# A change to a kernel

A Trainium2 kernel in raw Bass for eight cores. Each change is traced through the code before it is run; then its result is given, and at the end why.

## The inputs

From the reference program:

~~~python
kernel_name = 'mk_xattn_ffn_d2_seqx_r8_8f30dc'
~~~

The reference program's inputs, by name, type and shape, before any split over the cores:

~~~text
x: float32 [8, 128, 512]
ctx_4096: float32 [8, 128, 512]
mask_Bx1x4096_ff1: float32 [8, 1, 512]
mask_1x1xSxS2_ff0: float32 [1, 1, 128, 128]
L0_xattn_Wq: float32 [64, 128]
L0_xattn_bq: float32 [64]
L0_xattn_Wk: float32 [64, 128]
L0_xattn_bk: float32 [64]
L0_xattn_Wv: float32 [64, 128]
L0_xattn_bv: float32 [64]
L0_xattn_Wo: float32 [128, 64]
L0_xattn_bo: float32 [128]
L0_ffn_w_gate: float32 [1376, 512]
L0_ffn_w_up: float32 [1376, 512]
L0_ffn_w_down: float32 [512, 1376]
L1_xattn_Wq: float32 [4096, 512]
L1_xattn_Wk: float32 [1024, 512]
L1_xattn_Wv: float32 [1024, 512]
L1_xattn_Wo: float32 [512, 4096]
L1_xattn_q_norm_w: float32 [128]
L1_xattn_k_norm_w: float32 [128]
L1_ffn_w12: float32 [1024, 512]
L1_ffn_b12: float32 [1024]
L1_ffn_w3: float32 [512, 512]
L1_ffn_b3: float32 [512]
~~~

## The kernel

This version passes the check below. Parts that the changes do not touch are left out, as marked.

~~~python
from contextlib import ExitStack
import concourse.bass as bass
from concourse import mybir
F32 = mybir.dt.float32
FR = mybir.dt.float32r
ACT = mybir.ActivationFunctionType
ALU = mybir.AluOpType
AX_X = mybir.AxisListType.X
CORES = 8
P = 128
D = 512
KC = D // P
EPS = 1e-5
H0, DH0 = 8, 8
E0 = H0 * DH0
STACK = 32
NPATCH = D // P
MASKED = -1e30
KVH, GROUP, HD = 8, 4, 128
# ... lines 20 to 22 left out
STREAM = (["k0", "k1", "v0", "g0", "u0", "g1", "u1", "d0", "g2", "u2", "d1", "d2", "v1", "q0", "q1"]
# ... lines 24 to 26 left out
WHOLE = ("k0", "k1", "v0", "v1")
# ... lines 28 to 34 left out
DOWN = ["d0", "d1", "d2"]
GATE = ["g0", "g1", "g2"]
UP = ["u0", "u1", "u2"]
# ... lines 38 to 44 stand in the diff
def build(nc, A, out):
    with ExitStack() as ctx:
        def alloc(stack):
            return lambda name, shape, dt=F32: stack.enter_context(nc.sbuf_tensor(name, shape, dt))
        ps = ctx.enter_context(nc.psum_tensor("ps", [P, 8, 512], F32))
        g_ = alloc(ctx)
        stage = g_("stage", [P, STAGES, KC, D])
        x = g_("x", [P, D])
        xn = g_("xn", [P, D])
        hT = g_("hT", [P, KC, P])
        ctxT = g_("ctxT", [P, KC, P])
        ident = g_("ident", [P, P])
        neghalf = g_("neghalf", [P, KVH])
        stats = g_("stats", [P, 2, 6])
# ... lines 59 to 64 stand in the diff
        v = g_("v", [P, KVH, HD])
        ksum = g_("ksum", [P, KVH])
        kvar = g_("kvar", [P, KVH])
        krstd = g_("krstd", [P, KVH])
        norm_w = g_("norm_w", [P, 3])
        ones = g_("ones", [1, P])
        ones_r = g_("ones_r", [1, P], FR)
        with ExitStack() as l0:
            a_ = alloc(l0)
            ctx_nat = a_("ctx_nat", [P, D])
            wst = a_("wst", [P, 4, P])
            stack_col = a_("stack_col", [P, 6])
            q_sel = a_("q_sel", [P, 1])
# ... lines 78 to 100 stand in the diff
            mask1 = a_("mask1", [P, P])
            bias_in = a_("bias_in", [1, 3 * D])
            bias_hi = a_("bias_hi", [1, 3 * D], FR)
            bias_lo = a_("bias_lo", [1, 3 * D], FR)
            silu = a_("silu", [P, 2, D])
            gated = a_("gated", [P, 2, D])
            gT = a_("gT", [P, 2, KC, P])
            q_sq = a_("q_sq", [P, GROUP, HD])
            q_norm = a_("q_norm", [P, 2, GROUP, HD])
            qT = a_("qT", [P, 2, GROUP, P])
            qsum = a_("qsum", [P, GROUP])
            qvar = a_("qvar", [P, GROUP])
            rq = a_("rq", [P, GROUP])
            prob = a_("prob", [P, 2, GROUP, P])
            negmax = a_("negmax", [P, 2, GROUP])
            den = a_("den", [P, 2, GROUP])
            rden = a_("rden", [P, 2, GROUP])
            pT = a_("pT", [P, 2, GROUP, P])
            oT = a_("oT", [P, 2, GROUP, P])
# ... lines 120 to 130 stand in the diff
            s_done masked_ready negmax_ready exp_ready rden_ready pn_ready p_turned pT_ready
            pv_done oT_ready
# ... lines 133 to 148 stand in the diff
            return ps[:, bank:bank + 2, :].rearrange("p a (s n) -> p a s n", n=P)
        def heads(bank, n=GROUP):
            return ps[:, bank].rearrange("p (h d) -> p h d", h=n)
# ... lines 152 to 154 left out
            eng.wait_ge(w_in[slot_of(name)], 16 * (AT[name] // STAGES + 1))
        block = ctx.enter_context(nc.Block())
        @block.sync
# ... lines 158 to 168 stand in the diff
                if c >= STAGES:
                    sp.wait_ge(S["chunk_used"], c - STAGES + 1)
                n, w = PARTS.get(name, KC), WIDTH.get(name, D)
                sp.dma_start(stage[:, slot_of(name), 0:n, :w], A["weights"][c, :, 0:n, :w])\
# ... lines 173 to 175 left out
            for c in range(STAGES, len(STREAM)):
                if STREAM[c] == "q0":
                    sp.wait_ge(S["half0_ready"], 2)
                    sp.dma_start(mask1[:], A["mask1"]).then_inc(S["att_in"], 16)
                    sp.dma_start(bias_in[:], A["bias"]).then_inc(S["att_in"], 16)
                chunk_load(c)
            sp.wait_ge(S["x_ready"], 3)
            sp.dma_start(out, x[:]).then_inc(S["out_written"], 16)
            sp.wait_ge(S["out_written"], 16)
        @block.gpsimd
# ... lines 186 to 219 stand in the diff
            pool.wait_ge(S["kvar_ready"], 1)
            V.tensor_tensor(krstd[:], kvar[:], neghalf[:], ALU.pow).then_inc(S["krstd_ready"], 1)
# ... lines 222 to 228 stand in the diff
                    V.tensor_tensor(rq[:], qvar[:], neghalf[:, 0:GROUP], ALU.pow).then_inc(S["rq_ready"], 1)
                if 1 <= s <= KVH:
                    g = s - 1
                    pool.wait_ge(S["rden_ready"], g + 1)
                    V.tensor_tensor(prob[:, g % 2], prob[:, g % 2],
                                    rden[:, g % 2].unsqueeze(2).broadcast_to([P, GROUP, P]), ALU.mult)\
                     .then_inc(S["pn_ready"], 1)
                if s in BIAS_STEPS:
                    i = BIAS_STEPS.index(s)
                    cols = slice(i * D, (i + 1) * D)
                    pool.wait_ge(S["bias_hi_ready"], i + 1)
                    V.tensor_tensor(bias_lo[:, cols], bias_in[:, cols], bias_hi[:, cols].bitcast(F32), ALU.subtract)\
                     .then_inc(S["bias_lo_ready"], 1)
            ln_power(3)
        @block.scalar
# ... lines 244 to 262 stand in the diff
                copy(dst, heads(KV_BANKS[i])).then_inc(S[("k_copied", "v_copied")[i // 2]], 1)
            def exp0(u):
                act.wait_ge(S["st0_done"], u + 1)
                nc.scalar.activation(pT0[:, u], tiles(ST_BANKS[u]), ACT.Exp, scale=float(DH0) ** -0.5)\
# ... lines 267 to 296 stand in the diff
                    act.wait_ge(S["chunk_used"], used(DOWN[n - 2]))
                m = parts if rows == P else parts - 1
                last = copy(gT[:, n % 2, 0:m], heads(GT_BANK)[:, 0:m])
                if rows < P:
                    last.then_inc(S["gT_ready"], 1)
                    last = copy(gT[:rows, n % 2, m], heads(GT_BANK)[:rows, m])
                last.then_inc(S["gT_ready"], 1)
# ... lines 304 to 311 left out
            for n in range(2):
                act.wait_ge(S["kT_done"], n + 1)
                nc.scalar.activation(kT[:, 4 * n:4 * n + 4], heads(KT_BANKS[n]), ACT.Copy, scale=norm_w[:, 2:3])\
# ... lines 315 to 317 left out
            for s in range(STEPS):
                if 1 <= s <= KVH:
# ... lines 320 to 322 left out
                    copy(qT[:, g % 2], heads(QT_BANK)).then_inc(S["qT_ready"], 1)
                if s < KVH:
                    act.wait_ge(S["chunk_used"], used(f"q{s}"))
                    wait(act, S["qsum_ready"], s)
                    nc.scalar.activation(q_sq[:], heads(s % 2), ACT.Square).then_inc(S["sq_ready"], 1)
                if s in BIAS_STEPS:
                    i = BIAS_STEPS.index(s)
                    cols = slice(i * D, (i + 1) * D)
                    act.wait_ge(S["att_in"], 32)
                    copy(bias_hi[:, cols], bias_in[:, cols]).then_inc(S["bias_hi_ready"], 1)
                    if s == BIAS_STEPS[-1]:
                        copy(ones_r[:], ones[:]).then_inc(S["bias_hi_ready"], 1)
                if 1 <= s <= KVH:
                    act.wait_ge(S["negmax_ready"], g + 1)
                    for h in range(GROUP):
                        e = nc.scalar.activation(prob[:, g % 2, h], prob[:, g % 2, h], ACT.Exp,
                                                 bias=negmax[:, g % 2, h:h + 1], accum_out=den[:, g % 2, h:h + 1])
                    e.then_inc(S["exp_ready"], 1)
                if 2 <= s <= KVH + 1:
# ... lines 342 to 345 left out
                    copy(oT[:, g % 2], heads(OT_BANK)).then_inc(S["oT_ready"], 1)
            ln_evac(3)
            for j in range(2):
                act.wait_ge(*((S["half_done"], 1) if j == 0 else (S["chunk_used"], used("G"))))
                nc.scalar.activation(silu[:, j, :HALF], ps[:, j, :HALF], ACT.Silu).then_inc(S["silu_ready"], 1)
                act.wait_ge(S["g_turned"], NBLK + j + 1)
                copy(gT[:, 0, 2 * j:2 * j + 2], heads(G1T_BANKS[j])[:, 0:2]).then_inc(S["gT_ready"], 1)
# ... lines 353 to 384 stand in the diff
                                stack_col[:, 0:4:2].unsqueeze(2).broadcast_to([P, 2, 2 * P]), ALU.add)\
                 .then_inc(S["k_stack_ready"], 1)
            def max0(u):
                q, half = divmod(u, 2)
# ... lines 389 to 412 stand in the diff
            V.tensor_tensor(v_aug[:, :, :, 0:DH0],
                            ps[:, V0_BANK, 0:NPATCH * E0].rearrange("p (s h e) -> p s h e", s=NPATCH, h=H0),
                            bv0[:].rearrange("p (h e) -> p h e", e=DH0).unsqueeze(1).broadcast_to([P, NPATCH, H0, DH0]),
                            ALU.add).then_inc(S["v0_ready"], 1)
# ... lines 417 to 429 stand in the diff
            mask_gel(1)
            add0(1)
            def gate_up(n, bank, w=D):
# ... lines 433 to 444 stand in the diff
            dve.wait_ge(S["ksum_ready"], 1)
            V.tensor_scalar(kvar[:], ksum[:], 1.0 / HD, EPS, ALU.mult, ALU.add).then_inc(S["kvar_ready"], 1)
# ... lines 447 to 454 stand in the diff
                    dve.wait_ge(S["p_turned"], g + 1)
                    wait(dve, S["pv_done"], g - 1)
                    V.tensor_copy(pT[:, g % 2], heads(PT_BANK)).then_inc(S["pT_ready"], 1)
                if s < KVH:
                    dve.wait_ge(S["sq_ready"], s + 1)
# ... lines 460 to 466 stand in the diff
                    wait(dve, S["p_turned"], g - 1)
                    V.tensor_tensor(prob[:, g % 2], heads(S_BANK), mask1[:].unsqueeze(1).broadcast_to([P, GROUP, P]),
                                    ALU.add).then_inc(S["masked_ready"], 1)
                    dve.wait_ge(S["masked_ready"], g + 1)
                    V.tensor_reduce(negmax[:, g % 2], prob[:, g % 2], AX_X, ALU.max, negate=True)\
                     .then_inc(S["negmax_ready"], 1)
                if s < KVH:
                    dve.wait_ge(S["rq_ready"], s + 1)
                    wait(dve, S["q_turned"], s - 1)
                    V.tensor_tensor(q_norm[:, s % 2], heads(s % 2), rq[:].unsqueeze(2).broadcast_to([P, GROUP, HD]),
                                    ALU.mult).then_inc(S["qnorm_ready"], 1)
                if 1 <= s <= KVH:
# ... lines 479 to 485 stand in the diff
                V.tensor_tensor(gated[:, j, :HALF], ps[:, 2 + j, :HALF], silu[:, j, :HALF], ALU.mult)\
                 .then_inc(S["gated_ready"], 1)
            add_to_x(DOWN_BANK, "D")
        @block.tensor
        def _(pe):
            T = nc.tensor
            def part(name, p, o, src, start, stop, cols=None):
                chunk_in(pe, name)
                w, rows = WIDTH.get(name, D), src.shape[0]
                cols = cols or slice(0, w)
                last = T.matmul(o, src, stage[:rows, slot_of(name), p, cols], start=start, stop=stop)
                if p == PARTS.get(name, KC) - 1 and cols.stop == w:
                    last.then_inc(S["chunk_used"], 1)
                return last
            def kv(name, p):
                i = WHOLE.index(name)
                if p == 0:
# ... lines 503 to 511 stand in the diff
                if p == KC - 1:
                    last.then_inc(S["chunk_used"], 1)
            def turn(bank, src, n=KC, w=P):
                for k in range(n):
                    last = T.transpose(heads(bank)[:, k], src(k), ident[:])
# ... lines 517 to 524 stand in the diff
                                start=True, stop=True)
# ... lines 526 to 549 stand in the diff
                        cols = slice(patch * P, patch * P + P)
                        qs, ks = q_stack[rows, grp, cols], k_stack[rows, grp, cols]
                        last = T.matmul(tiles(bank)[:, a, s], ks if turned else qs, qs if turned else ks,
# ... lines 553 to 641 stand in the diff
                if n:
                    pe.wait_ge(S["gT_ready"], turned_parts(n - 1))
                for k in range(-(-w // P)):
                    cols = min(P, w - k * P)
                    last = T.transpose(heads(GT_BANK)[:cols, k], gated[:, n % 2, k * P:k * P + cols], ident[:])
                last.then_inc(S["g_turned"], 1)
            def down(n, start, stop, w=D):
                pe.wait_ge(S["gT_ready"], turned_parts(n))
                parts = -(-w // P)
                for k in range(parts):
                    rows = min(P, w - k * P)
# ... lines 653 to 660 stand in the diff
            pe.wait_ge(S["v_copied"], 1)
            turn_gated(0)
# ... lines 663 to 670 left out
            for n in range(2):
                turn(KT_BANKS[n], lambda h: k_norm[:, 4 * n + h]).then_inc(S["kT_done"], 1)
            down(2, False, True, LASTW)
            for p in range(3):
                kv("v1", p)
# ... lines 676 to 682 stand in the diff
                        part(f"o{s - 3}", h, ps[:, WO_BANK], oT[:, (s - 3) % 2, h],
                             s == 3 and h == 0, s == STEPS - 1 and h == GROUP - 1)
                if s < KVH:
                    project(f"q{s}", s % 2, range(KC if s == 1 else 2))
                if 1 <= s <= KVH:
# ... lines 688 to 690 left out
                    turn(QT_BANK, lambda h: q_norm[:, g % 2, h]).then_inc(S["q_turned"], 1)
                if s < KVH and s != 1:
                    project(f"q{s}", s % 2, range(2, KC))
                if 2 <= s <= KVH + 1:
# ... lines 695 to 697 left out
                    turn(PT_BANK, lambda h: prob[:, g % 2, h]).then_inc(S["p_turned"], 1)
                if s == STEPS - 1:
                    pe.wait_ge(S["bias_hi_ready"], 4)
                    pe.wait_ge(S["bias_lo_ready"], 3)
                    for bank, cols in ((0, slice(0, HALF)), (1, slice(HALF, D)), (2, slice(D, D + HALF)),
                                       (3, slice(D + HALF, 2 * D)), (DOWN_BANK, slice(2 * D, 3 * D))):
                        o = ps[:, bank, :cols.stop - cols.start]
                        T.matmul(o, ones_r[:], bias_hi[:, cols], start=True, stop=False)
                        T.matmul(o, ones_r[:], bias_lo[:, cols], start=False, stop=False)
# ... lines 707 to 710 left out
                if 1 <= s <= KVH:
# ... lines 712 to 714 left out
                    for h in range(GROUP):
                        last = T.matmul(heads(S_BANK)[:, h], qT[:, g % 2, h], kT[:, g], start=True, stop=True)
                    last.then_inc(S["s_done"], 1)
                if 3 <= s <= KVH:
                    output(range(2))
                if 2 <= s <= KVH + 1:
# ... lines 721 to 725 left out
                    T.matmul(ps[:, OT_BANK], v[:, g], pT[:, g % 2].rearrange("p h n -> p (h n)"), start=True, stop=True)\
                     .then_inc(S["pv_done"], 1)
# ... lines 728 to 736 stand in the diff
                    last.then_inc(S["half_done"], 1)
            def half_turn(j):
                pe.wait_ge(S["gated_ready"], NBLK + j + 1)
                for k in range(2):
                    last = T.transpose(heads(G1T_BANKS[j])[:, k], gated[:, j, k * P:(k + 1) * P], ident[:])
                last.then_inc(S["g_turned"], 1)
            def half_down(j):
                pe.wait_ge(S["gT_ready"], turned_parts(NBLK - 1) + j + 1)
                for k in range(2 * j, 2 * j + 2):
                    part("D", k, ps[:, DOWN_BANK], gT[:, 0, k], False, k == KC - 1)
# ... lines 747 to 754 left out
def kernel(**inputs):
# ... lines 756 to 759 left out
    def stack(w, group, parts):
        o = np.zeros((P,) + w.shape[1:], w.dtype)
        for h in range(4):
            for r in range(parts):
                at = STACK * h + DH0 * r
                o[at:at + DH0] = w[(4 * group + h) * DH0:(4 * group + h + 1) * DH0]
        return o
    wst = np.zeros((P, 4, P), np.float32)
    stack_col = np.zeros((P, 6), np.float32)
    mask_sel = np.zeros((1, P), np.float32)
    for grp in range(2):
# ... lines 771 to 779 left out
    wo0 = np.zeros((P, 2, P), np.float32)
# ... lines 781 to 816 left out
    for b in range(CORES):
        ctx = a["ctx_4096"][b]
# ... lines 819 to 826 left out
    A = {n[3:]: nc.dram_tensor(n, v.shape, mybir.dt.from_np(v.dtype), kind="ExternalInput").ap()
# ... lines 828 to 832 left out
~~~

## The check

Each version is built for the chip and then run in the instruction-level simulator with its race detector on. The run must end, and the outputs must be finite and agree with the reference within bounds. A version can fail by a data race, a semaphore race, a deadlock, NaN or inf, wrong values, a read of memory that it has not written, or a refusal by the build. The simulator fills memory that was never written with NaN and refuses most reads of bytes that still belong to an earlier tile.

## Change 1, to the kernel above

~~~diff
--- before.py
+++ after.py
@@ -38,7 +38,7 @@
 HALF = D // 2
 BIAS_STEPS = (3, 4, 5)
 STEPS = KVH + 3
-FILL = 12
+FILL = 16
 def wait(eng, sem, value):
     if value > 0:
         eng.wait_ge(sem, value)
@@ -59,6 +59,7 @@
         meanvar = g_("meanvar", [P, 2])
         vareps = g_("vareps", [P, 1])
         rstd = g_("rstd", [P, 1])
+        q_eps = g_("q_eps", [P, 1])
         k_raw = g_("k_raw", [P, KVH, HD])
         k_norm = g_("k_norm", [P, KVH, HD])
         kT = g_("kT", [P, KVH, P])
@@ -78,23 +79,25 @@
             q_bias = a_("q_bias", [P, 2])
             wv0 = a_("wv0", [P, E0])
             bv0 = a_("bv0", [P, E0])
-            sel_rows = a_("sel_rows", [2, P + 1])
+            sel_f32 = a_("sel_f32", [2, STACK * 4])
+            sel_rows = a_("sel_rows", [2, STACK * 4], FR)
             mask_row = a_("mask_row", [1, D])
             mask_step = a_("mask_step", [1, D])
-            key_rows = a_("key_rows", [2, D])
+            key_ones = a_("key_ones", [2, D])
+            key_rows = a_("key_rows", [2, D], FR)
             q_stack = a_("q_stack", [P, 2, D])
             k_stack = a_("k_stack", [P, 2, D])
-            v_aug = a_("v_aug", [P, NPATCH, H0, DH0 + 1])
+            v_aug = a_("v_aug", [P, NPATCH, H0, STACK])
             neg_pad = a_("neg_pad", [P, 2, 4, P])
             pT0 = a_("pT0", [P, 4, 2, 4, P])
-            rden0 = a_("rden0", [P, NPATCH, H0])
+            o_raw = a_("o_raw", [P, 2, 4, P])
+            rden0 = a_("rden0", [P, 2, 4 * GROUP])
             o_tile = a_("o_tile", [P, NPATCH, E0])
             gel = a_("gel", [P, 2, P])
             gel_masked = a_("gel_masked", [P, 2, P])
             wo0 = a_("wo0", [P, 2, P])
-            bo0 = a_("bo0", [P, 1])
+            bo_row = a_("bo_row", [1, P])
             mask_g = a_("mask_g", [P, 2, P])
-            mask_b = a_("mask_b", [P, D])
             zeros = a_("zeros", [P, D], mybir.dt.bfloat16)
         with ExitStack() as l1:
             a_ = alloc(l1)
@@ -120,11 +123,11 @@
         names = """x_in wst_in early_in ctxT_in ctx_in value_in late_in att_in out_written
             ident_zero ident_ready const_ready zeros_ready
             chunk_used
-            ln_step ln_rstd xn_ready ln_turned hT_ready
-            sel_zero key_zero wst_ready q_sel_ready q_bias_ready mask_step_ready mask_ready factor_ready
-            k_stack_done q_stack_done k_stack_ready q_stack_ready v0_done v0_ready vaug_ready neg_zero
-            s0_done max0_ready max_done max_ready st0_done exp0_ready pv0_done rden0_ready o0_ready
-            oT0_done gelu_ready gel_ready wo0_done bo_ready xb_ready half0_ready stats_ready x_ready
+            stats_ready mean_ready var_ready ln_rstd xn_ready ln_turned hT_ready q_eps_ready
+            sel_zero sel_built sel_ready ones_built key_ready wst_ready q_sel_ready q_bias_ready mask_step_ready
+            mask_ready factor_ready k_stack_done q_stack_done k_stack_ready q_stack_ready q_max_ready
+            v0_done v0_ready vaug_zero vaug_ready neg_zero s0_done max0_ready max_turned st0_done exp0_ready pv0_done
+            o_raw_ready o_raw_turned rden0_ready o0_ready oT0_done gelu_ready gel_ready wo0_done half0_ready x_ready
             k_copied v_copied ksq_ready ksum_ready kvar_ready krstd_ready knorm_ready kT_done kT_copied
             half_done silu_ready gated_ready g_turned gT_ready
             sq_ready qsum_ready qvar_ready rq_ready qnorm_ready q_turned qT_ready
@@ -133,16 +136,17 @@
             bias_hi_ready bias_lo_ready""".split()
         S = {n: ctx.enter_context(nc.semaphore(n)) for n in names}
         w_in = [ctx.enter_context(nc.semaphore(f"w_in{i}")) for i in range(STAGES)]
-        K0_BANK, Q0_BANK = 4, 6
-        ST_BANKS = 4, 0, 2, 4
-        V0_BANK, PV0_BANK, WO0_BANKS, OT0_BANKS = 3, 6, (1, 4), (2, 3)
-        KV_BANKS = 0, 5, 6, 6
-        LN_BANK, GT_BANK, DOWN_BANK = 4, 6, 7
+        K0_BANK, Q0_BANK, V0_BANK = 4, 6, 3
+        S_BANKS = 0, 2, 4, 2
+        MAX_BANKS = 0, 2
+        ST_BANKS = 0, 4, 2, 0
+        PV0_BANKS, TURN0_BANKS = (4, 2), (5, 3)
+        KV_BANKS = 6, 7, 6, 6
+        LN_BANKS = 4, 5
+        GT_BANK, DOWN_BANK = 6, 7
         KT_BANKS = 4, 5
         G1T_BANKS = 6, 4
         QT_BANK, S_BANK, PT_BANK, OT_BANK, WO_BANK = 2, 3, 4, 5, 6
-        def pv0(q):
-            return ps[:, PV0_BANK + q, 0:2 * H0 * (DH0 + 1)].rearrange("p (a h e) -> p a h e", a=2, h=H0)
         def pair_cols(q):
             return slice(2 * P * q, 2 * P * (q + 1))
         def tiles(bank):
@@ -158,11 +162,11 @@
         def _(sp):
             sp.dma_start(x[:], A["x"]).then_inc(S["x_in"], 16)
             sp.dma_start(wst[:], A["wst"]).then_inc(S["wst_in"], 16)
-            sp.dma_start(stack_col[:], A["stack_col"]).then_inc(S["early_in"], 16)
-            sp.dma_start(mask_row[:], A["mask"]).then_inc(S["early_in"], 16)
-            sp.wait_ge(S["sel_zero"], 1)
-            sp.dma_start(sel_rows[0:1, 0:P], A["mask_sel"]).then_inc(S["early_in"], 16)
-            sp.dma_start(sel_rows[1:2, 1:P + 1], A["mask_sel"]).then_inc(S["early_in"], 16)
+            sp.dma_start(ctx_nat[:], A["ctx"]).then_inc(S["ctx_in"], 16)
+            sp.dma_start(wv0[:], A["wv0"]).then_inc(S["ctx_in"], 16)
+            sp.dma_start(bv0[:], A["bv0"].partition_broadcast(P)).then_inc(S["value_in"], 16)
+            sp.dma_start(norm_w[:, 0:2], A["norm_w"]).then_inc(S["late_in"], 16)
+            sp.dma_start(bo_row[:], A["bo0"].rearrange("d o -> o d")).then_inc(S["late_in"], 16)
             sp.dma_start(ctxT[:], A["ctxT"]).then_inc(S["ctxT_in"], 16)
             def chunk_load(c):
                 name = STREAM[c]
@@ -186,34 +190,31 @@
         def _(pool):
             V = nc.gpsimd
             V.memset(neghalf[:], -0.5).then_inc(S["const_ready"], 1)
-            V.memset(sel_rows[:], 0.0).then_inc(S["sel_zero"], 1)
             V.memset(zeros[:], 0.0).then_inc(S["zeros_ready"], 1)
+            V.memset(key_ones[:], 1.0).then_inc(S["ones_built"], 1)
+            V.memset(sel_f32[:], 0.0).then_inc(S["sel_zero"], 1)
             V.memset(ident[:], 0.0).then_inc(S["ident_zero"], 1)
             V.memset(ones[:], 1.0).then_inc(S["const_ready"], 1)
-            V.memset(v_aug[:], 1.0).then_inc(S["vaug_ready"], 1)
+            V.memset(v_aug[:], 0.0).then_inc(S["vaug_zero"], 1)
+            pool.wait_ge(S["sel_zero"], 1)
+            V.affine_select(out=sel_f32[:].rearrange("p (h c) -> p h c", c=STACK),
+                            in_=sel_f32[:].rearrange("p (h c) -> p h c", c=STACK),
+                            compare_op=ALU.not_equal, fill=1.0, base=-3 * DH0,
+                            pattern=[[0, 4], [1, STACK]], channel_multiplier=-1).then_inc(S["sel_built"], 1)
             pool.wait_ge(S["ident_zero"], 1)
             V.affine_select(out=ident[:], in_=ident[:], compare_op=ALU.not_equal, fill=1.0, base=0,
                             pattern=[[-1, P]], channel_multiplier=1).then_inc(S["ident_ready"], 1)
-            V.memset(key_rows[:], 1.0).then_inc(S["key_zero"], 1)
             def ln_power(i):
-                pool.wait_ge(S["ln_step"], 2 * i + 2)
+                pool.wait_ge(S["var_ready"], i + 1)
                 V.tensor_tensor(rstd[:], vareps[:], neghalf[:, 0:1], ALU.pow).then_inc(S["ln_rstd"], 1)
             pool.wait_ge(S["const_ready"], 2)
             pool.wait_ge(S["wst_in"], 16)
             V.memset(wst[:].rearrange("p m (h c) -> p m h c", c=STACK)[:, 1::2, :, DH0:3 * DH0], 0.0)\
              .then_inc(S["wst_ready"], 1)
             ln_power(0)
-            pool.wait_ge(S["early_in"], 16 * 4)
-            pool.wait_ge(S["key_zero"], 1)
-            V.tensor_scalar(mask_step[:], mask_row[:], 0.0, -MASKED, ALU.is_gt, ALU.mult).then_inc(S["mask_step_ready"], 1)
-            pool.wait_ge(S["mask_step_ready"], 1)
-            V.tensor_scalar(key_rows[0:1, :], mask_step[:], MASKED, None, ALU.add).then_inc(S["mask_ready"], 1)
             V.memset(neg_pad[:], 0.0).then_inc(S["neg_zero"], 1)
-            pool.wait_ge(S["late_in"], 16 * 6)
-            V.tensor_scalar(mask_b[:], mask_b[:], bo0[:], None, ALU.mult).then_inc(S["bo_ready"], 1)
-            pool.wait_ge(S["bo_ready"], 1)
-            pool.wait_ge(S["xn_ready"], 2)
-            V.tensor_tensor(x[:], x[:], mask_b[:], ALU.add).then_inc(S["xb_ready"], 1)
+            pool.wait_ge(S["vaug_zero"], 1)
+            V.memset(v_aug[:, :, :, DH0:DH0 + 1], 1.0).then_inc(S["vaug_ready"], 1)
             ln_power(1)
             pool.wait_ge(S["k_copied"], 2)
             V.tensor_tensor(k_norm[:], k_raw[:], k_raw[:], ALU.mult).then_inc(S["ksq_ready"], 1)
@@ -222,7 +223,6 @@
             pool.wait_ge(S["krstd_ready"], 1)
             V.tensor_tensor(k_norm[:], k_raw[:], krstd[:].unsqueeze(2).broadcast_to([P, KVH, HD]), ALU.mult)\
              .then_inc(S["knorm_ready"], 1)
-            ln_power(2)
             for s in range(STEPS):
                 if s < KVH:
                     pool.wait_ge(S["qvar_ready"], s + 1)
@@ -244,19 +244,21 @@
         def _(act):
             def copy(o, i):
                 return nc.scalar.activation(o, i, ACT.Copy)
-            act.dma_start(ctx_nat[:], A["ctx"]).then_inc(S["ctx_in"], 16)
-            act.dma_start(wv0[:], A["wv0"]).then_inc(S["ctx_in"], 16)
-            act.dma_start(bv0[:], A["bv0"].partition_broadcast(P)).then_inc(S["value_in"], 16)
+            act.dma_start(mask_row[:], A["mask"]).then_inc(S["early_in"], 16)
+            act.dma_start(stack_col[:], A["stack_col"]).then_inc(S["early_in"], 16)
             mask_pairs = A["mask"].rearrange("o (q a n) -> o a q n", q=2, a=2)
-            for dst, src in ((mask_b[:], A["mask"].rearrange("a s -> (a s)").partition_broadcast(P)),
-                             (bo0[:], A["bo0"]), (wo0[:], A["wo0"]), (norm_w[:, 0:2], A["norm_w"]),
-                             (mask_g[0:E0], mask_pairs[0, 0].partition_broadcast(E0)),
-                             (mask_g[E0:P], mask_pairs[0, 1].partition_broadcast(E0))):
-                act.dma_start(dst, src).then_inc(S["late_in"], 16)
+            act.dma_start(mask_g[0:E0], mask_pairs[0, 0].partition_broadcast(E0)).then_inc(S["late_in"], 16)
+            act.dma_start(mask_g[E0:P], mask_pairs[0, 1].partition_broadcast(E0)).then_inc(S["late_in"], 16)
+            act.dma_start(wo0[:], A["wo0"]).then_inc(S["late_in"], 16)
+            act.wait_ge(S["sel_built"], 1)
+            copy(sel_rows[:], sel_f32[:]).then_inc(S["sel_ready"], 1)
+            act.wait_ge(S["ones_built"], 1)
+            copy(key_rows[:], key_ones[:]).then_inc(S["key_ready"], 1)
             def q_evac(q):
+                act.wait_ge(S["q_stack_done"], q + 1)
                 for g in range(2):
-                    nc.scalar.activation(q_stack[:, g, pair_cols(q)], ps[:, Q0_BANK + q, g * 2 * P:(g + 1) * 2 * P], ACT.Identity,
-                                         bias=q_bias[:, g:g + 1]).then_inc(S["q_stack_ready"], 1)
+                    nc.scalar.activation(q_stack[:, g, pair_cols(q)], ps[:, Q0_BANK + q, g * 2 * P:(g + 1) * 2 * P],
+                                         ACT.Identity, bias=q_bias[:, g:g + 1]).then_inc(S["q_stack_ready"], 1)
             def kv_copy(i):
                 act.wait_ge(S["chunk_used"], used(WHOLE[i]))
                 dst = (k_raw, v)[i // 2][:, 4 * (i % 2):4 * (i % 2) + 4]
@@ -267,30 +269,25 @@
                   .then_inc(S["exp0_ready"], 1)
             def gelu0(q):
                 act.wait_ge(S["oT0_done"], q + 1)
-                nc.scalar.activation(gel[:, q], ps[:, OT0_BANKS[q], 0:P], ACT.Gelu).then_inc(S["gelu_ready"], 1)
+                nc.scalar.activation(gel[:, q], ps[:, PV0_BANKS[q], 0:P], ACT.Gelu).then_inc(S["gelu_ready"], 1)
             act.wait_ge(S["q_bias_ready"], 1)
-            for q in range(2):
-                act.wait_ge(S["q_stack_done"], q + 1)
-                q_evac(q)
-            act.wait_ge(S["max_done"], 1)
             q_evac(0)
-            exp0(0)
-            act.wait_ge(S["max_done"], 2)
             q_evac(1)
-            exp0(1)
-            exp0(2)
-            exp0(3)
+            for u in range(4):
+                exp0(u)
             gelu0(0)
+            gelu0(1)
             kv_copy(0)
-            gelu0(1)
             kv_copy(1)
             def ln_evac(i):
-                act.wait_ge(S["ln_turned"], i)
-                copy(hT[:], heads(LN_BANK)).then_inc(S["hT_ready"], 1)
+                for half in range(2):
+                    act.wait_ge(S["ln_turned"], 2 * i - 1 + half)
+                    copy(hT[:, 2 * half:2 * half + 2], heads(LN_BANKS[half])[:, 0:2]).then_inc(S["hT_ready"], 1)
             def gate(n, bank, w=D):
                 act.wait_ge(S["chunk_used"], used(GATE[n]))
+                act.wait_ge(S["ln_rstd"], 2)
                 wait(act, S["gated_ready"], n - 1)
-                nc.scalar.activation(silu[:, n % 2, :w], ps[:, bank, :w], ACT.Silu).then_inc(S["silu_ready"], 1)
+                nc.scalar.activation(silu[:, n % 2, :w], ps[:, bank, :w], ACT.Silu, scale=rstd[:]).then_inc(S["silu_ready"], 1)
             def gated_evac(n, parts=KC, rows=P):
                 act.wait_ge(S["g_turned"], n + 1)
                 if n >= 2:
@@ -353,32 +350,45 @@
         @block.vector
         def _(dve):
             V = nc.vector
-            def stats_of(i, half):
-                n = D // 2
-                V.bn_stats(stats[:, half], x[:, half * n:(half + 1) * n]).then_inc(S["stats_ready"], 1)
-            def normalize(i, halves=1):
-                dve.wait_ge(S["stats_ready"], 2 * i + 2)
-                V.bn_aggr(meanvar[:], stats[:]).then_inc(S["ln_step"], 1)
-                dve.wait_ge(S["ln_step"], 2 * i + 1)
-                V.tensor_scalar(vareps[:], meanvar[:, 1:2], EPS, None, ALU.add).then_inc(S["ln_step"], 1)
-                dve.wait_ge(S["ln_rstd"], i + 1)
-                for q in range(2):
-                    V.tensor_scalar(xn[:, pair_cols(q)], x[:, pair_cols(q)], meanvar[:, 0:1], rstd[:],
+            def stats_of(half=None):
+                n = HALF
+                src = x[:] if half is None else x[:, half * n:(half + 1) * n]
+                V.bn_stats(stats[:, half or 0], src).then_inc(S["stats_ready"], 1)
+            def mean_of(i, parts=1):
+                dve.wait_ge(S["stats_ready"], i + 1 + (i >= 1))
+                V.bn_aggr(meanvar[:], stats[:, 0:parts]).then_inc(S["mean_ready"], 1)
+                dve.wait_ge(S["mean_ready"], i + 1)
+            def variance(i):
+                V.tensor_scalar(vareps[:], meanvar[:, 1:2], EPS, None, ALU.add).then_inc(S["var_ready"], 1)
+            def normalize(i, parts=1):
+                dve.wait_ge(S["ln_rstd"], 1 if i == 0 else 3)
+                n = D // parts
+                for h in range(parts):
+                    V.tensor_scalar(xn[:, h * n:(h + 1) * n], x[:, h * n:(h + 1) * n], meanvar[:, 0:1], rstd[:],
                                     ALU.subtract, ALU.mult).then_inc(S["xn_ready"], 1)
-            def layer_norm(i):
-                dve.wait_ge(S["x_ready"], i - 1)
+            def center(i, parts=1):
+                mean_of(i, parts)
                 for half in range(2):
-                    stats_of(i, half)
-                normalize(i)
-            dve.wait_ge(S["x_in"], 16)
-            for half in range(2):
-                stats_of(0, half)
-            normalize(0)
-            dve.wait_ge(S["early_in"], 16 * 4)
+                    cols = slice(half * HALF, (half + 1) * HALF)
+                    V.tensor_scalar(xn[:, cols], x[:, cols], meanvar[:, 0:1], None, ALU.subtract).then_inc(S["xn_ready"], 1)
+                variance(i)
+                if i == 2:
+                    dve.wait_ge(S["var_ready"], i + 1)
+                    V.tensor_scalar(q_eps[:], vareps[:], EPS, None, ALU.mult).then_inc(S["q_eps_ready"], 1)
+            dve.wait_ge(S["early_in"], 32)
+            V.tensor_scalar(mask_step[:], mask_row[:], 0.0, -MASKED, ALU.is_gt, ALU.mult).then_inc(S["mask_step_ready"], 1)
             V.scalar_tensor_tensor(q_sel[:], stack_col[:, 4:5], 1.0, stack_col[:, 5:6], ALU.add, ALU.add)\
              .then_inc(S["q_sel_ready"], 1)
+            dve.wait_ge(S["mask_step_ready"], 1)
+            dve.wait_ge(S["key_ready"], 1)
+            V.tensor_scalar(key_rows[0:1, :], mask_step[:], MASKED, None, ALU.add).then_inc(S["mask_ready"], 1)
+            dve.wait_ge(S["x_in"], 16)
+            stats_of()
+            mean_of(0)
+            variance(0)
             dve.wait_ge(S["q_sel_ready"], 1)
             V.tensor_scalar(q_bias[:], stack_col[:, 1:4:2], q_sel[:], None, ALU.mult).then_inc(S["q_bias_ready"], 1)
+            normalize(0, 2)
             def k_evac(q):
                 dve.wait_ge(S["k_stack_done"], q + 1)
                 V.tensor_tensor(k_stack[:, :, pair_cols(q)], ps[:, K0_BANK + q].rearrange("p (g n) -> p g n", g=2),
@@ -389,24 +399,32 @@
                 dve.wait_ge(S["s0_done"], u + 1)
                 V.tensor_reduce(neg_pad[:, q].rearrange("p s (h c) -> p h s c", c=STACK)
                                 [:, 2 * half:2 * half + 2, :, 3 * DH0 + 1],
-                                tiles(2 * half), AX_X, ALU.max, negate=True).then_inc(S["max0_ready"], 1)
+                                tiles(S_BANKS[u]), AX_X, ALU.max, negate=True).then_inc(S["max0_ready"], 1)
+            def q_max(q):
+                dve.wait_ge(S["max_turned"], q + 1)
+                stack = q_stack[:, :, pair_cols(q)].rearrange("p g (s n) -> p s g n", n=P)
+                V.tensor_tensor(stack, ps[:, MAX_BANKS[q]].rearrange("p (s g n) -> p s g n", s=2, g=2), stack, ALU.add)\
+                 .then_inc(S["q_max_ready"], 1)
+            def o_evac(q):
+                dve.wait_ge(S["pv0_done"], q + 1)
+                V.tensor_copy(o_raw[:, q], heads(PV0_BANKS[q])).then_inc(S["o_raw_ready"], 1)
             def out0(q):
-                dve.wait_ge(S["pv0_done"], q + 1)
-                both = slice(2 * q, 2 * q + 2)
-                V.reciprocal(rden0[:, both].unsqueeze(3), pv0(q)[:, :, :, DH0:DH0 + 1]).then_inc(S["rden0_ready"], 1)
+                dve.wait_ge(S["o_raw_turned"], q + 1)
+                o = ps[:, TURN0_BANKS[q]].rearrange("p (h c) -> p h c", c=STACK)
+                V.reciprocal(rden0[:, q].unsqueeze(2), o[:, :, DH0:DH0 + 1]).then_inc(S["rden0_ready"], 1)
                 dve.wait_ge(S["rden0_ready"], q + 1)
-                V.tensor_tensor(o_tile[:, both].rearrange("p s (h e) -> p s h e", e=DH0), pv0(q)[:, :, :, 0:DH0],
-                                rden0[:, both].unsqueeze(3).broadcast_to([P, 2, H0, DH0]), ALU.mult)\
+                V.tensor_tensor(o_tile[:, 2 * q:2 * q + 2].rearrange("p s (h e) -> p (s h) e", e=DH0), o[:, :, 0:DH0],
+                                rden0[:, q].unsqueeze(2).broadcast_to([P, 4 * GROUP, DH0]), ALU.mult)\
                  .then_inc(S["o0_ready"], 1)
             def mask_gel(q):
                 dve.wait_ge(S["gelu_ready"], q + 1)
                 V.tensor_tensor(gel_masked[:, q], gel[:, q], mask_g[:, q], ALU.mult).then_inc(S["gel_ready"], 1)
             def add0(q):
                 dve.wait_ge(S["wo0_done"], q + 1)
-                V.tensor_tensor(x[:, pair_cols(q)], ps[:, WO0_BANKS[q], 0:2 * P], x[:, pair_cols(q)], ALU.add)\
+                V.tensor_tensor(x[:, pair_cols(q)], ps[:, TURN0_BANKS[q], 0:2 * P], x[:, pair_cols(q)], ALU.add)\
                  .then_inc(S["half0_ready"], 1)
                 dve.wait_ge(S["half0_ready"], q + 1)
-                stats_of(1, q)
+                stats_of(q)
             dve.wait_ge(S["vaug_ready"], 1)
             dve.wait_ge(S["value_in"], 16)
             dve.wait_ge(S["v0_done"], 1)
@@ -417,13 +435,19 @@
             k_evac(0)
             k_evac(1)
             dve.wait_ge(S["neg_zero"], 1)
-            for u in range(4):
-                max0(u)
-            dve.wait_ge(S["late_in"], 16 * 6)
+            max0(0)
+            max0(1)
+            dve.wait_ge(S["q_stack_ready"], 4)
+            q_max(0)
+            max0(2)
+            max0(3)
+            q_max(1)
+            dve.wait_ge(S["late_in"], 16 * 5)
             V.tensor_scalar(norm_w[:, 2:3], norm_w[:, 0:1], norm_w[:, 1:2], float(HD) ** -0.5,
                             ALU.mult, ALU.mult).then_inc(S["factor_ready"], 1)
-            dve.wait_ge(S["xb_ready"], 1)
+            o_evac(0)
             out0(0)
+            o_evac(1)
             mask_gel(0)
             out0(1)
             add0(0)
@@ -433,12 +457,13 @@
                 dve.wait_ge(S["silu_ready"], n + 1)
                 dve.wait_ge(S["chunk_used"], used(UP[n]))
                 wait(dve, S["g_turned"], n - 1)
-                V.tensor_tensor(gated[:, n % 2, :w], ps[:, bank, :w], silu[:, n % 2, :w], ALU.mult)\
+                V.scalar_tensor_tensor(gated[:, n % 2, :w], ps[:, bank, :w], rstd[:], silu[:, n % 2, :w],
+                                       ALU.mult, ALU.mult)\
                  .then_inc(S["gated_ready"], 1)
             def add_to_x(bank, last):
                 dve.wait_ge(S["chunk_used"], used(last))
                 V.tensor_tensor(x[:], x[:], ps[:, bank], ALU.add).then_inc(S["x_ready"], 1)
-            normalize(1)
+            center(1, 2)
             gate_up(0, 1)
             dve.wait_ge(S["ksq_ready"], 1)
             V.tensor_reduce(ksum[:], k_norm[:], AX_X, ALU.add).then_inc(S["ksum_ready"], 1)
@@ -447,8 +472,11 @@
             gate_up(1, 3)
             gate_up(2, 1, LASTW)
             add_to_x(DOWN_BANK, "d2")
-            layer_norm(2)
+            dve.wait_ge(S["x_ready"], 1)
+            stats_of()
+            center(2)
             dve.wait_ge(S["att_in"], 32)
+            dve.wait_ge(S["q_eps_ready"], 1)
             for s in range(STEPS):
                 if 2 <= s <= KVH + 1:
                     g = s - 2
@@ -460,7 +488,7 @@
                     V.tensor_reduce(qsum[:], q_sq[:], AX_X, ALU.add).then_inc(S["qsum_ready"], 1)
                     dve.wait_ge(S["qsum_ready"], s + 1)
                     wait(dve, S["rq_ready"], s)
-                    V.tensor_scalar(qvar[:], qsum[:], 1.0 / HD, EPS, ALU.mult, ALU.add).then_inc(S["qvar_ready"], 1)
+                    V.tensor_scalar(qvar[:], qsum[:], 1.0 / HD, q_eps[:], ALU.mult, ALU.add).then_inc(S["qvar_ready"], 1)
                 if 1 <= s <= KVH:
                     g = s - 1
                     dve.wait_ge(S["s_done"], g + 1)
@@ -479,7 +507,11 @@
                     dve.wait_ge(S["exp_ready"], g + 1)
                     V.reciprocal(rden[:, g % 2], den[:, g % 2]).then_inc(S["rden_ready"], 1)
             add_to_x(WO_BANK, f"o{KVH - 1}")
-            layer_norm(3)
+            dve.wait_ge(S["x_ready"], 2)
+            stats_of()
+            mean_of(3)
+            variance(3)
+            normalize(3)
             for j in range(2):
                 dve.wait_ge(S["silu_ready"], NBLK + j + 1)
                 dve.wait_ge(*((S["half_done"], 2) if j == 0 else (S["chunk_used"], used("U"))))
@@ -503,9 +535,9 @@
                     chunk_in(pe, name)
                     if i == 0:
                         pe.wait_ge(S["ctxT_in"], 16)
-                        pe.wait_ge(S["exp0_ready"], 2)
+                        pe.wait_ge(S["q_stack_ready"], 2)
                     elif i == 1:
-                        pe.wait_ge(S["exp0_ready"], 4)
+                        pe.wait_ge(S["q_stack_ready"], 4)
                     else:
                         pe.wait_ge(S[("k_copied", "v_copied")[i - 2]], 1)
                 last = T.matmul(ps[:, KV_BANKS[i]], ctxT[:, p], stage[:, slot_of(name), p], start=p == 0, stop=p == KC - 1)
@@ -517,8 +549,10 @@
                 return last
             pe.wait_ge(S["ident_ready"], 1)
             pe.wait_ge(S["zeros_ready"], 1)
-            for _ in range(FILL):
-                T.matmul(ps[:, 0], zeros[:, 0:P], zeros[:], start=True, stop=True)
+            def fill(bank, n):
+                for _ in range(n):
+                    T.matmul(ps[:, bank], zeros[:, 0:P], zeros[:], start=True, stop=True)
+            fill(0, FILL)
             pe.wait_ge(S["ctx_in"], 32)
             for s in range(NPATCH):
                 last = T.matmul(ps[:, V0_BANK, s * E0:(s + 1) * E0], ctx_nat[:, s * P:(s + 1) * P], wv0[:],
@@ -526,24 +560,26 @@
             last.then_inc(S["v0_done"], 1)
             def group(g):
                 return slice(g * 2 * P, (g + 1) * 2 * P)
-            def stacks(q):
-                if q == 0:
-                    pe.wait_ge(S["wst_ready"], 1)
+            def k_stacks(q):
                 pe.wait_ge(S["xn_ready"], q + 1)
-                cols = pair_cols(q)
                 for g in range(2):
-                    T.matmul(ps[:, K0_BANK + q, group(g)], wst[:, 2 * g], xn[:, cols], start=g == 0, stop=False)
-                for g in range(2):
-                    last = T.matmul(ps[:, Q0_BANK + q, group(g)], wst[:, 2 * g + 1], xn[:, cols], start=g == 0, stop=g == 1)
-                last.then_inc(S["q_stack_done"], 1)
+                    T.matmul(ps[:, K0_BANK + q, group(g)], wst[:, 2 * g], xn[:, pair_cols(q)], start=g == 0, stop=False)
+                pe.wait_ge(S["sel_ready"], 1)
                 pe.wait_ge(S["mask_ready"], 1)
                 for g in range(2):
-                    last = T.matmul(ps[:, K0_BANK + q, group(g)], sel_rows[:, 0:P], key_rows[:, cols], start=False, stop=g == 1)
+                    last = T.matmul(ps[:, K0_BANK + q, group(g)], sel_rows[:], key_rows[:, pair_cols(q)],
+                                    start=False, stop=g == 1)
                 last.then_inc(S["k_stack_done"], 1)
+            def q_stacks(q):
+                pe.wait_ge(S["wst_ready"], 1)
+                for g in range(2):
+                    last = T.matmul(ps[:, Q0_BANK + q, group(g)], wst[:, 2 * g + 1], xn[:, pair_cols(q)],
+                                    start=g == 0, stop=g == 1)
+                last.then_inc(S["q_stack_done"], 1)
             def score_tiles(bank, u, turned):
                 q, half = divmod(u, 2)
                 for s in range(4):
-                    grp, patch = s // 2, 2 * q + s % 2
+                    patch, grp = 2 * q + s // 2, s % 2
                     for a in range(2):
                         h = 2 * half + a
                         rows = slice(STACK * h, STACK * h + STACK)
@@ -553,89 +589,99 @@
                                         start=True, stop=True)
                 return last
             def scores(u):
-                q, half = divmod(u, 2)
-                pe.wait_ge(S["k_stack_ready"], q + 1)
+                q = u // 2
+                pe.wait_ge(S["k_stack_ready"], (1, 1, 2, 2)[u])
                 pe.wait_ge(S["q_stack_ready"], 2 * q + 2)
                 if u == 1:
                     pe.wait_ge(S["v0_ready"], 1)
-                if u >= 2:
-                    pe.wait_ge(S["max0_ready"], u - 1)
-                score_tiles(2 * half, u, False).then_inc(S["s0_done"], 1)
-            def add_max(q):
+                if u == 3:
+                    pe.wait_ge(S["max0_ready"], 2)
+                score_tiles(S_BANKS[u], u, False).then_inc(S["s0_done"], 1)
+            def turn_max(q):
                 pe.wait_ge(S["max0_ready"], 2 * q + 2)
                 for s in range(4):
-                    last = T.matmul(ps[:, Q0_BANK + q, s * P:(s + 1) * P], neg_pad[:, q, s], ident[:],
-                                    start=False, stop=s == 3, skip_group_check=True)
-                last.then_inc(S["max_done"], 1)
+                    last = T.transpose(heads(MAX_BANKS[q])[:, s], neg_pad[:, q, s], ident[:])
+                last.then_inc(S["max_turned"], 1)
             def scores_turned(u):
-                q, half = divmod(u, 2)
-                pe.wait_ge(S["q_stack_ready"], 4 + 2 * q + 2)
-                if u == 0:
-                    pe.wait_ge(S["k_stack_ready"], 2)
-                elif u < 3:
-                    pe.wait_ge(S["max0_ready"], u + 2)
-                else:
+                pe.wait_ge(S["q_max_ready"], u // 2 + 1)
+                if u == 1:
+                    pe.wait_ge(S["max0_ready"], 3)
+                if u == 3:
                     pe.wait_ge(S["exp0_ready"], 1)
                 score_tiles(ST_BANKS[u], u, True).then_inc(S["st0_done"], 1)
-            def times_v0(u):
-                q, half = divmod(u, 2)
-                pe.wait_ge(S["exp0_ready"], u + 1)
-                for a in range(2):
-                    for s in range(4):
-                        patch, head = 2 * q + s % 2, 4 * (s // 2) + 2 * half + a
-                        last = T.matmul(pv0(q)[:, s % 2, head], pT0[:, u, a, s], v_aug[:, patch, head],
+            def times_v0(q):
+                pe.wait_ge(S["exp0_ready"], 2 * q + 2)
+                for s in range(4):
+                    for h in range(4):
+                        half, a = divmod(h, 2)
+                        last = T.matmul(heads(PV0_BANKS[q])[STACK * h:STACK * h + STACK, s],
+                                        v_aug[:, 2 * q + s // 2, 4 * (s % 2) + h], pT0[:, 2 * q + half, a, s],
                                         start=True, stop=True)
-                if half == 1:
-                    last.then_inc(S["pv0_done"], 1)
+                last.then_inc(S["pv0_done"], 1)
+            def turn_raw(q):
+                pe.wait_ge(S["o_raw_ready"], q + 1)
+                turn(TURN0_BANKS[q], lambda s: o_raw[:, q, s]).then_inc(S["o_raw_turned"], 1)
             def turn_o0(q):
                 pe.wait_ge(S["o0_ready"], q + 1)
-                T.transpose(ps[:, OT0_BANKS[q], 0:P], o_tile[:, 2 * q:2 * q + 2].rearrange("p a e -> p (a e)"), ident[:])\
+                T.transpose(ps[:, PV0_BANKS[q], 0:P], o_tile[:, 2 * q:2 * q + 2].rearrange("p a e -> p (a e)"), ident[:])\
                  .then_inc(S["oT0_done"], 1)
+            def bias_patches(q):
+                pe.wait_ge(S["late_in"], 16 * 5)
+                T.matmul(ps[:, TURN0_BANKS[q], 0:2 * P], bo_row[:], mask_row[:, pair_cols(q)], start=True, stop=False)
             def out_patches(q):
                 pe.wait_ge(S["gel_ready"], q + 1)
                 for a in range(2):
-                    last = T.matmul(ps[:, WO0_BANKS[q], a * P:(a + 1) * P], wo0[:, a], gel_masked[:, q],
-                                    start=True, stop=True)
+                    last = T.matmul(ps[:, TURN0_BANKS[q], a * P:(a + 1) * P], wo0[:, a], gel_masked[:, q],
+                                    start=False, stop=a == 1)
                 last.then_inc(S["wo0_done"], 1)
-            stacks(0)
-            stacks(1)
+            k_stacks(0)
+            q_stacks(0)
+            k_stacks(1)
             scores(0)
+            q_stacks(1)
             scores(1)
+            fill(6, 4)
             scores(2)
-            add_max(0)
+            turn_max(0)
             scores(3)
+            fill(7, 3)
             scores_turned(0)
+            fill(7, 2)
             scores_turned(1)
-            add_max(1)
+            kv("k0", 0)
+            turn_max(1)
+            kv("k0", 1)
             times_v0(0)
+            kv("k0", 2)
             scores_turned(2)
+            scores_turned(3)
+            turn_raw(0)
+            kv("k0", 3)
+            turn_o0(0)
+            bias_patches(0)
             times_v0(1)
-            scores_turned(3)
-            kv("k0", 0)
-            times_v0(2)
-            turn_o0(0)
-            kv("k0", 1)
-            times_v0(3)
-            pe.wait_ge(S["late_in"], 16 * 6)
-            kv("k0", 2)
+            kv("k1", 0)
+            turn_raw(1)
             out_patches(0)
-            kv("k0", 3)
+            kv("k1", 1)
             turn_o0(1)
-            kv("k1", 0)
-            kv("k1", 1)
+            bias_patches(1)
+            kv("k1", 2)
             out_patches(1)
-            kv("k1", 2)
             kv("k1", 3)
-            for p in range(3):
+            for p in range(2):
                 kv("v0", p)
             def ln_turn(i):
-                pe.wait_ge(S["xn_ready"], 2 * i + 2)
-                turn(LN_BANK, lambda k: xn[:, k * P:(k + 1) * P]).then_inc(S["ln_turned"], 1)
-            def ln_wait(i):
-                pe.wait_ge(S["hT_ready"], i)
+                for half in range(2):
+                    pe.wait_ge(S["xn_ready"], 2 * i + half if i < 3 else 6)
+                    turn(LN_BANKS[half], lambda k: xn[:, (2 * half + k) * P:(2 * half + k + 1) * P], 2)\
+                        .then_inc(S["ln_turned"], 1)
+            def ln_wait(i, k):
+                pe.wait_ge(S["hT_ready"], 2 * i - 1 + k // 2)
             def project(name, bank, parts=range(KC), start=True):
                 w = WIDTH.get(name, D)
                 for k in parts:
+                    ln_wait(1 if name in GATE + UP else 2, k)
                     part(name, k, ps[:, bank, :w], hT[:, k], start and k == 0, k == KC - 1)
             def turn_gated(n, w=D):
                 pe.wait_ge(S["gated_ready"], n + 1)
@@ -653,8 +699,8 @@
                     part(DOWN[n], k, ps[:, DOWN_BANK], gT[:rows, n % 2, k],
                          start and k == 0, stop and k == parts - 1)
             ln_turn(1)
+            kv("v0", 2)
             kv("v0", 3)
-            ln_wait(1)
             project("g0", 0)
             project("u0", 1)
             project("g1", 2)
@@ -676,7 +722,6 @@
             pe.wait_ge(S["kT_copied"], 2)
             ln_turn(2)
             kv("v1", 3)
-            ln_wait(2)
             for s in range(STEPS):
                 def output(parts):
                     for h in parts:
@@ -728,9 +773,9 @@
                 if s >= 3:
                     output(range(2, GROUP))
             ln_turn(3)
-            ln_wait(3)
             def half_project(name, bank, j):
                 for k in range(KC):
+                    ln_wait(3, k)
                     last = part(name, k, ps[:, bank, :HALF], hT[:, k], False, k == KC - 1,
                                 slice(j * HALF, (j + 1) * HALF))
                 if j == 0:
~~~

### Trace

1. Diff hunks, in order.
 - FILL goes from 12 to 16. `q_eps` is new.
 - The l0 buffers change: `sel_f32`, FR `sel_rows`/`key_rows`, `key_ones`, wider `v_aug`, `o_raw`, `rden0` [P,2,16] and `bo_row`. `mask_b` and `bo0` go.
 - The semaphore list changes: `ln_step` splits into `mean_ready` and `var_ready`, and others are added.
 - The bank map changes: `S_BANKS`, `MAX_BANKS`, `PV0_BANKS`, `TURN0_BANKS`, `LN_BANKS`.
 - The sync and scalar queues exchange DMAs.
 - Pool builds the selector with affine_select and drops the mask and bias work.
 - ACT rounds to FR, evacuates hT in halves, and scales Silu by rstd.
 - DVE gets `center`, `q_max` and `o_evac`, scales gate_up by `rstd`, and feeds `q_eps` to qvar.
 - PE gets split stacks, `turn_max`, turned PV, fills, a bias matmul, half-wise `ln_turn` and a per-k `ln_wait`.

2. DMA counts. `late_in`: sync gives norm_w and bo_row, scalar gives two mask_g halves and wo0, so 5*16 = 80, which matches `16 * 5`. `early_in`: mask_row and stack_col give 32, matching the DVE wait. `ctx_in` is 32 and `value_in` is 16. All waits ask for the full total.

3. Selector. `base=-3*DH0`, pattern [1,32], multiplier -1 gives -24 + c - p. Row 0 gets its one at c = 24 and row 1 at c = 25, in each of four blocks. Pool waits `sel_zero`, ACT waits `sel_built`, PE waits `sel_ready`. For `key_rows`, ACT writes both rows, DVE waits `key_ready` before rewriting row 0, and PE waits `mask_ready`. Each read has its writer ahead of it. bo_row and mask_row feed a K=1 fp32 matmul; mask_row's arrival reaches PE through early_in, then mask_ready.

4. Layer-0 banks. scores(0) uses banks 0,1; scores(1) uses 2,3, with `v0_ready` freeing 3; scores(2) uses 4,5, freed by `k_stack_ready` 2; scores(3) reuses 2,3 after `max0_ready` 2. fill(6,4) follows q_stack_ready 2, so q_evac(0) has read bank 6; fill(7,..) follows q_stack_ready 4. turn_max(0) on bank 0 waits max0 2, and turn_max(1) on bank 2 waits max0 4. scores_turned: u=0 after q_max 1, u=1 on banks 4,5 after max0 3, u=2 after q_max 2, u=3 after exp0 1. times_v0(0) on bank 4 waits exp0 2, and times_v0(1) on bank 2 waits exp0 4. Bank reuse closes here on those waits.

5. PV operands. `v_aug[:, patch, head]` is [128,32] and the output sits at partitions 32h..32h+31, so the four heads occupy four quadrants and each s has its own columns. start=True clears bits only, as the Trainium skill's PSUM page states, so finished columns keep their data. Row 8 of each block carries the ones column, written by the memset that follows `vaug_zero`; rows 9..31 are zero. `rden0` reads only column DH0.

6. Could the new order deadlock? PE: times_v0(0), then turn_raw(0) needs o_raw 1 (DVE o_evac(0), needs pv0 1). turn_o0(0) needs o0 1, then times_v0(1). DVE o_evac(1) then gets pv0 2, mask_gel(0) follows gelu0(0), and turn_raw(1) and out_patches(0) follow. No cycle shows.

7. Layer-norm scalars. stats_ready totals 1, 3, 4, 5 at i = 0..3; the wait `i + 1 + (i >= 1)` gives 1, 3, 4, 5. mean_ready and var_ready each rise once per i. ln_power runs for 0, 1 and 3, so ln_rstd reaches 1, 2, 3; normalize waits 1 or 3 and gate waits 2. gate_up's rstd read follows silu_ready, which follows ACT's ln_rstd 2. vareps is rewritten only after its pool reader is done.

8. xn_ready. normalize(0, 2) increments once per part, so 2 in all; k_stacks waits `q + 1`, which is 1 and 2. center(1, 2) loops over two halves: counts 3 and 4. center(2): 5 and 6. normalize(3) with parts=1: 7.

9. Does ln_turn use those counts? It waits `2 * i + half if i < 3 else 6`. For i=1, half 0 waits 2 and half 1 waits 3. The first half of center(1) is only done at 3 and the second at 4. For i=2 the waits are 4 and 5 against the needed 5 and 6. For i=3 the wait is 6 against the needed 7. Each is one short; the old line waited `2 * i + 2`, which was 4 at i=1.

10. Does another wait order it? PE reaches `ln_turn(1)` after out_patches(1), kv("k1", 3) and kv("v0", 0..1). The DVE waits on that path are gel_ready 2 and o0_ready 2. DVE then still runs add0(0), add0(1) (waiting `wo0_done` 2, which PE signals in out_patches(1)), stats_of(1), bn_aggr and center(1). kv("v0", 0) waits k_copied 1, an ACT copy of KV bank 6, unrelated to xn. The printed kv waits name nothing DVE does after add0(1). So xn_ready ≥ 2 was met back in layer 0, and the transposes of xn[:, 0:256] are unordered with DVE's write of those columns in center(1).

11. The second half: xn_ready ≥ 3 says xn[:, 0:256] is centred, while the transposes read xn[:, 256:512], whose write gives 4. That is unordered too. The engines run independent streams joined only by semaphores, as the Trainium skill's overview states, so nothing else holds PE back.

12. hT is downstream: ACT waits `2 * i - 1 + half` on ln_turned (1,2 / 3,4 / 5,6), and ln_wait asks `2 * i - 1 + k // 2`, consistent with two increments per i. These only pass on what the transposes read.

13. Space: l0 grows by a few KiB (v_aug 1152 to 4096 bytes, o_raw 4096, key_ones 2048, less mask_b 2048); STAGES is left out, so no total can be formed.

14. Ranking. The layer-0 part holds together in steps 2 to 7. The first fault met is at ln_turn(1): a TensorE read of xn with no order against the VectorE write of the same bytes, on every schedule, and repeated at i=2 and i=3. Stale values would follow too, but the race detector should report first. A data race is the expected result.

Verdict before the run: it fails with a data race (chance of passing: 3 in 100).

### Result

The version failed with a data race.

~~~text
RaceCondition: Single-core race (core 0)
WRITE(xn) without proper synchronization with prior op READ(xn) which is PE instruction #172, but this WRITE is only synchronized with PE instructions through #168.
Prior Instruction I-860 :  PE Matmult wait:S[xn_ready]>=2 out=[dt.float32@ps_set+2048:[[4096, 128], [1, 128]]] in=[dt.float32@ident_set:[[128, 128], [1, 128]], dt.float32@xn_set:[[512, 128], [1, 128]]] start_tensor_calc=True stop_tensor_calc=True is_transpose=True tile_size=(128, 128) tile_position=(0, 0) 
Current Instruction I-454 : DVE TensorScalarPtr wait:S[mean_ready]>=2 out=[dt.float32@xn_set:[[512, 128], [1, 256]]] in=[dt.float32@x_set:[[512, 128], [1, 256]], dt.float32@meanvar_set:[[2, 128], [1, 1]]] op0=AluOpType.subtract reverse0=False op1=AluOpType.bypass reverse1=False apply_transpose=False is_tensor_scalar_addr=False is_scalar_tensor_tensor=False is_tensor_tensor_scan=False negate_second_output=False  update:S[xn_ready]++1
~~~

## Trying a fix

Steps 9 and 10 found it. PE #172 waits `xn_ready` >= 2 and writes at `ps_set+2048`, bank 4: half 0 of `ln_turn(1)`. I-454, waiting `mean_ready` >= 2, is `center(1, 2)` writing columns 0 to 255. The waits must be 3, 4; 5, 6; and 7.

~~~diff
--- before.py
+++ after.py
@@ -674,5 +674,5 @@
             def ln_turn(i):
                 for half in range(2):
-                    pe.wait_ge(S["xn_ready"], 2 * i + half if i < 3 else 6)
+                    pe.wait_ge(S["xn_ready"], 2 * i + 1 + half if i < 3 else 7)
                     turn(LN_BANKS[half], lambda k: xn[:, (2 * half + k) * P:(2 * half + k + 1) * P], 2)\
                         .then_inc(S["ln_turned"], 1)
~~~

Each transpose now waits for the increment of the write it reads, which also puts the reads of banks 3 and 5 in `add0` ahead of their reuse. DVE reaches counts 4, 6 and 7 without anything PE does after those waits, so no cycle arises, and no space changes. The remaining risk is a fault in the reworked layer 0, the float32r operands or the left-out lines that this race hid; the printed counts agree, so passing is likely. Chance of passing: 88 in 100.

The patched version passed the check.

The run confirms that the one changed wait closes the reported race and that the simulator meets no second fault; the patched version was not run on a chip. The patch cures the fault at all three calls of `ln_turn` and adds no more order than the data needs. It gives up only overlap that was unsafe, and the half-wise hand-over stays.

The forecast's "also puts the reads of banks 3 and 5 in `add0` ahead of their reuse" credits the patch wrongly: the old second-half wait for 3 followed both `add0` calls already.

## Why change 1 failed

The deciding rule is from the Trainium skill's overview: engines run independent streams joined only by semaphores. A wait on a running count therefore orders a read only if it asks for at least the total after the write that the read consumes. A chip could thus transpose the old layer-0 `xn` or a half-written one, giving wrong values (not run). The kernel before the change was protected by the wait for `2 * i + 2`, the full count.

The trace in hindsight. Steps 8 to 11 decided it, and they hold in what the verdict needs: the counts, the waits one short of them, and the unordered pair that the message reports. Step 14's "Stale values would follow too" was not run.

One detail of step 10 is false. DVE runs `add0(0)` before `mask_gel(1)`, so `gel_ready` 2 already covers it; after that count DVE still runs `add0(1)` with its `stats_of(1)`, and then `center(1, 2)`. The verdict does not depend on it.

The pass of the patched version, with only this wait changed, bears out in the simulator the bank reuse of step 4, the absence of a deadlock in step 6 and the counts of step 7. It also shows that the space, for which step 13 could form no total, suffices. Step 10 rested on the printed waits, with a few PE lines left out; the message confirms its unordered pair.

To carry over. When a change splits a producer into parts or alters how often it increments a semaphore, list the running total after each increment and compare every consumer's wait with the total of the write it reads, at the first, middle and last index.
